# A change to a kernel

A Trainium2 kernel in raw Bass. Each change is traced through the code before it is run; then its result is given, and at the end why.

## The inputs

From the reference program:

~~~python
kernel_name = 'mk_gnn_preln_d2_gnn_r8_1e8d78'
~~~

The reference program's inputs, by name, type and shape:

~~~text
x: float32 [3750, 256]
src: int32 [120000]
dst: int32 [120000]
edge_type_8: int32 [120000]
L0_gnn_conv_weights: float32 [8, 4, 256, 64]
L0_gnn_attn_l: float32 [8, 4, 64]
L0_gnn_attn_r: float32 [8, 4, 64]
L0_gnn_h_bias: float32 [256]
L1_gnn_basis: float32 [4, 256, 256]
L1_gnn_comp: float32 [8, 4]
L1_gnn_loop_w: float32 [256, 256]
L1_gnn_h_bias: float32 [256]
L1_gnn_ln_gamma: float32 [256]
L1_gnn_ln_beta: float32 [256]
~~~

## The kernel

This version passes the check below. Parts that the changes do not touch are left out, as marked.

~~~python
from contextlib import ExitStack
import concourse.bass as bass
import numpy as np
from concourse import mybir
N, E, D, NREL, NH, HD = 3750, 120000, 256, 8, 4, 64
NB = 30
TAIL = N - (NB - 1) * 128
PAIRS = (E + NB * 255) // 256
CH = 2 * PAIRS
G = 32
KT = -(-CH // 128)
PAD = KT * 128 - CH
GROUPS = [(PAD, G - PAD)] + [(k, G) for k in range(G, KT * 128, G)]
SLOTS = E // 128 + NB
TWOS = (SLOTS - NB) // 2 * 2
END1 = G + TWOS
# ... lines 17 to 22 stand in the diff
PARTS = (slice(0, 112), slice(112, ER))
EP = E + 128
ROW0 = D + NH
WIDE = NREL * (ROW0 + NH)
CW = 424
FAR = 1048576.0
NEG = -1e30
CUT = 1e31
BIG = float(2.0**100)
F32, I32, BF16, FR = mybir.dt.float32, mybir.dt.int32, mybir.dt.bfloat16, mybir.dt.float32r
UPPER = -4096
ND = 5
CUTS = 15
SIGNS = 21
TURN = 25
EASED = 15
ALU = mybir.AluOpType
ACT = mybir.ActivationFunctionType
AX = mybir.AxisListType.X
VE, SE, SYE = mybir.EngineType.DVE, mybir.EngineType.Activation, mybir.EngineType.SP
def program(nc, x, src, dst, et, w0, al, ar, hb0, basis, comp, loopw, hb1, gam, bet, out):
    tab0 = nc.dram_tensor("tab0", [NB * 128 * NREL, ROW0], F32).ap()
    tab1 = nc.dram_tensor("tab1", [NB * 128 * NREL, D], F32).ap()
    w1d = nc.dram_tensor("w1d", [128, 2, 2048], F32).ap()
    xn = nc.dram_tensor("xn", [NB, 128, D], F32).ap()
    tab1p = tab1.rearrange("(q r) f -> q (r f)", r=NREL)
    sdst = nc.dram_tensor("sdst", [EP, 1], F32).ap()
    skey = nc.dram_tensor("skey", [EP, 1], F32).ap()
    okey = nc.dram_tensor("okey", [E], F32).ap()
    place = nc.dram_tensor("place", [N, 1], F32).ap()
    dlt = nc.dram_tensor("dlt", [KT * 128, 128], BF16).ap()
    typ = nc.dram_tensor("typ", [KT * 128, 128], BF16).ap()
    qd = nc.dram_tensor("qd", [KT * 128, 127], F32).ap()
    maskd = nc.dram_tensor("maskd", [6, KT, 4, 4, G], F32).ap()
    rtot = nc.dram_tensor("rtot", [ER], F32).ap()
    ctx = ExitStack()
    with ctx:
        def sb(name, shape, dt=F32):
            return ctx.enter_context(nc.sbuf_tensor(name, shape, dt))
        def sem(name):
            return ctx.enter_context(nc.semaphore(name))
        def over(name, shape, dt, at):
# ... lines 65 to 68 left out
        ACC = sb("ACC", [128, NB * ROW0])
        z_at = nc.sbuf_base
        Z = sb("Z", [128, 2 * G * ROW0])
# ... lines 72 to 79 left out
        OHZ = sb("OHZ", [128, 2 * G * 128])
        OH = OHZ.rearrange("p (s k d) -> p s k d", s=2, d=128)
        ERB = ACC[:, 6656:6656 + NB * 32]
        DLB = OHZ[:, G * 128:].bitcast(BF16).rearrange("p (s k e) -> p s k e", s=2, e=128)
# ... lines 84 to 98 left out
        IDX = sb("IDX", [128, 130])
        before, ident, after = IDX[:, 0:128], IDX[:, 1:129], IDX[:, 2:130]
# ... lines 101 to 120 left out
        MT = ACC[:, 5632:7680]
# ... lines 122 to 156 left out
        ERG = sb("ERG", [128, G // 2, 96], BF16)
# ... lines 158 to 170 left out
        EV = sb("EV", [128, G * 4])
        E2 = sb("E2", [128, G * 4])
# ... lines 173 to 201 left out
        PB = [ctx.enter_context(nc.psum_tensor(f"PB{i}", [128, 512], F32)) for i in range(8)]
# ... lines 203 to 205 left out
        def sort_if_needed(e):
# ... lines 207 to 212 left out
            def chain(s, base):
                done = [0]
                def link(ins):
                    ins.then_inc(s, 1)
                    done[0] += 1
                    hold(s, base + done[0])
                return link, done
# ... lines 220 to 225 left out
            def piece(i, second):
                link, done = chain(q_c[second], i * (28 if second else 26))
                e.dma_start(di, dst[bass.ds(i * ER, ER)].rearrange("(p o) -> p o", o=1)).then_inc(q_l[second], 16)
                e.dma_start(dr, dst[bass.ds(i * ER, ER)].rearrange("(o q) -> o q", o=1).to_broadcast([ER, ER]))\
                    .then_inc(q_l[second], 16)
                if second:
                    e.dma_start(key, okey[bass.ds(i * ER, ER)].rearrange("(p o) -> p o", o=1)).then_inc(q_l[second], 16)
                hold(q_l[second], (i + 1) * (48 if second else 32))
                e.indirect_dma_start(cnt, None, place, bass.IndirectOffsetOnAxis(ap=di, axis=0)).then_inc(q_g[second], 16)
# ... lines 235 to 247 left out
                e.indirect_dma_start(place, bass.IndirectOffsetOnAxis(ap=qn[:, 0:1], axis=0), new, None,
                                     bounds_check=N - 1, oob_is_err=False).then_inc(q_s[second], 16)
                if second:
                    link(e.tensor_tensor(pos, cnt, rank, ALU.add))
                    link(e.tensor_copy(qn[:, 1:2], pos))
                    at = bass.IndirectOffsetOnAxis(ap=qn[:, 1:2], axis=0)
# ... lines 254 to 257 left out
                assert done[0] == (28 if second else 26), done
            with e.If(e.value_load(flag[0:1, 0:1], min_val=0, max_val=E) > 0):
                link, done = chain(q_a, 0)
# ... lines 261 to 302 left out
        s_sr, s_pair, s_add, s_acc, s_o1, s_ge, s_pl = (
            sem(f"s_{n}") for n in ("sr", "pair", "add", "acc", "o1", "ge", "pl"))
# ... lines 305 to 330 left out
        NG = len(GROUPS)
# ... lines 332 to 334 left out
        NPAIR = CH // 2
        NUNIT = len(UNITS)
# ... lines 337 to 350 left out
        def pair_no(g, q):
            return (GROUPS[g][0] - PAD) // 2 + q
        def units_before(k):
            return sum(a < k for a, n in UNITS)
        def units_of(g):
            k0, n = GROUPS1[g]
            return range(units_before(k0), units_before(k0 + n))
# ... lines 358 to 363 left out
        def scored(g, half):
            return sum(halves(i) for i in range(g)) + half + 1
        def all_scored(g):
            return scored(g, halves(g) - 1)
        def mask_loads(g):
            return 1 if GROUPS[g][1] == G else 4
# ... lines 370 to 377 left out
        def landed(layer, g, k):
            if layer == 0:
                return d_fe[g % 2][0], sum(16 * GROUPS[i][1] for i in range(g % 2, g + 1, 2))
            before = sum(16 * GROUPS[i][1] for i in range(g % 2, NG, 2)) if k == 0 else 0
            return d_fe[g % 2][k], before + sum(16 * (part(i, c) == k) for i in range(g % 2, g + 1, 2) for c in range(GROUPS1[i][1])
                                               if not absent(GROUPS1[i][0] + c))
        def part(g, c):
            return c // 4 if g == len(GROUPS1) - 1 else c // 8
        def absent(k):
            return k < UNITS[0][0]
        def rows0(g):
            return FE[:, g % 2, 0:GROUPS[g][1], :]
        def rows1(g, k):
            return FE[:, g % 2, k, 0:D]
        def added_by(g):
            return NPAIR + units_before(GROUPS1[g][0] + GROUPS1[g][1])
        def finished_in(g):
            return g - 4
        def product_of(r, j):
            return 5 * NB + (5 * r if r < finished_in(NG - 1) else 4 * r + finished_in(NG - 1)) + j + 1
        def own_product(r):
            return product_of(r, 4) if r < finished_in(NG - 1) else product_of(NB, 0) + r - finished_in(NG - 1)
        def moved(r, j):
            return 3 * NB + 4 * r + j + 1
        LATE = finished_in(NG - 1)
        def flip_bank(r):
            return PB[4 if r >= LATE else 1]
        def quarter_bank(r, j):
            return PB[2 + j % 2 if r >= LATE else (0, 6, 7, 1)[j]]
        def own_bank(r):
            return PB[2 + r - LATE if r >= LATE else 0]
        def flipped(r):
            return HTL[max(r - LATE, 0)]
        def block_rows(e, engine, r, t):
            if r == NB - 1:
                return t[full:full + min(128, t.shape[0] - full)]
            at = nc.values_load_multi_w_load_instructions(
                nbi[0:1, r:r + 1], engines=[engine], min_val=0, max_val=(NB - 2) * 128, skip_runtime_bounds_check_because=
                "the table of ranks holds the numbers of blocks 0 to NB - 2, times 128")[1]
            return t[bass.ds(at[0], 128)]
        class Order:
            def __init__(self, own):
                self.own, self.count, self.past = own, {}, []
            def of(self, s=None):
                s = s or self.own
                self.count[s.num] = n = self.count.get(s.num, 0) + 1
                self.past = [(s, n), *self.past[:1]]
                return s, 1
            def last(self, k=1):
                return self.past[k - 1]
        def head_rows(n):
            return (lambda t: t.rearrange("p (h k) -> p h k", h=4),
# ... lines 430 to 438 stand in the diff
            return t.rearrange("p (r f) -> p r f", f=D)
        def heads(t):
            return t[:, :, 0:NREL * ROW0].rearrange("p c (r f) -> p c r f", f=ROW0)[:, :, :, D:ROW0]
        def stores(b):
            return 16 * (b // 2)
        def by_chunk(t):
            return t.rearrange("(t p) -> p t", p=128)
        ctx.enter_context(nc.allow_non_contiguous_dma(reason="columns of at most 125 words"))
        block = ctx.enter_context(nc.Block())
        @block.sync
        def _(sp):
            def load_x(i):
                a, b = XS[i]
                sp.dma_start(X[:, a:b, :], x[a * 128:b * 128, :].rearrange("(b p) f -> p b f", p=128)).then_inc(d_x[i], 16)
            load_x(0)
            for j in range(4):
                n = slice(512 * j, 512 * j + 512)
                sp.dma_start(W0[:, :, n], w0.rearrange("(c p) n -> p c n", p=128)[:, :, n]).then_inc(d_w[j], 16)
            load_x(1)
            for a, t in enumerate((al, ar)):
                sp.dma_start(ALR[a], t.rearrange("(o r) h d -> o (r h d)", o=1).to_broadcast([128, 2048])).then_inc(d_a[a], 16)
            def load_behind(b):
                if b == 0:
                    load_x(2)
                if b == 1:
                    for p in PARTS:
                        sp.dma_start(DN.bitcast(I32)[p, :], dst.rearrange("(p c) -> p c", c=EC)[p, :]).then_inc(d_e[0], 16)
                        sp.dma_start(SN.bitcast(I32)[p, :], src.rearrange("(p c) -> p c", c=EC)[p, :]).then_inc(d_e[1], 16)
                if b == 2:
                    for p in PARTS:
                        sp.dma_start(TN.bitcast(I32)[p, :], et.rearrange("(p c) -> p c", c=EC)[p, :]).then_inc(d_e[3], 16)
                if b in (4, 8):
                    load_x(3 + b // 8)
                if b == 9:
                    sp.dma_start(X[0:TAIL, NB - 1, :], x[full:N, :]).then_inc(d_x[5], 16)
                if b in (16, 28):
                    c = b // 28
                    sp.wait_ge(s_w1p, c + 1)
                    sp.dma_start(w1d[:, c, :], (PRD, W0[:, 0, :])[c]).then_inc(d_w1, 16)
            to = tab0.rearrange("(b p r) f -> b p r f", p=128, r=NREL)
            for b in range(NB):
                if b == ND - 1:
# ... lines 481 to 500 left out
                width = D if b < ND else ROW0
                sp.dma_start(to[b][:, :, 0:width], ST[:, b % 2, :, 0:width]).then_inc(d_tab[b % 2], 16)
# ... lines 503 to 524 left out
            def load_targets(g):
                k0, n = GROUPS[g]
                sp.dma_start(DLB[:, g % 2, 0:n, :].rearrange("p k e -> p (k e)"),
                             dlt[k0:k0 + n, :].rearrange("(o k) e -> o (k e)", o=1).to_broadcast([128, n * 128])
                             ).then_inc(d_dlb[g % 2], 16)
            def load_types(g):
                k0, n = GROUPS[g]
                a = -(-n // 8)
                sp.dma_start(TY[0:32 * a, g % 2, 0:128 * n // a],
                             typ[k0:k0 + n, :].rearrange("(a k) e -> a (k e)", a=a).unsqueeze(1).to_broadcast([a, 32, 128 * n // a])
                             ).then_inc(d_ty[g % 2], 16)
            def load_masks(g):
                k0, n = GROUPS[g]
                w = 4 // mask_loads(g)
                for h in range(0, 4, w):
                    sp.dma_start(MK[:, :, n * h:n * h + n * w],
                                 maskd[:, k0 // 128, k0 % 128 // G, h:h + w, k0 % G:k0 % G + n].rearrange("(o i) h k -> o i (h k)", o=1)).then_inc(d_gm, 16)
            def load_steps(g):
                k0, n = GROUPS[g]
                sp.dma_start(QQ[0:4 * n, 1:128],
                             qd[k0:k0 + n, :].unsqueeze(0).to_broadcast([4, n, 127])).then_inc(d_gq, 16)
# ... lines 546 to 623 left out
        def _(pool):
# ... lines 625 to 655 left out
                pool.wait_ge(d_a[c], 16)
            for i in range(8):
                a, c, u = i // 4, i // 2 % 2, i % 2
                n = slice(1024 * u, 1024 * u + 1024)
                if i > 1:
                    pool.wait_ge(s_fr, i - 1)
                pool.tensor_tensor(PRD[:, n], W0[:, c, n], ALR[a][:, n], ALU.mult).then_inc(*o.of(s_fm))
            pool.wait_ge(d_b, 32)
            pool.wait_ge(d_m, 16)
            pool.wait_ge(s_wh, 8)
            pool.wait_ge(s_fr, 8)
            def relation_weights(c, relations):
                for r in relations:
                    w = (PRD, W0[:, 0, :])[c][:, 256 * r:256 * r + 256]
                    pool.tensor_scalar(w, BAS[:, c, 0, :], cmp_[:, 4 * r:4 * r + 1], None, ALU.mult).then_inc(*o.of())
                    for b in range(1, 4):
                        pool.wait_ge(*o.last())
                        pool.tensor_scalar(MT[:, 512:768], BAS[:, c, b, :], cmp_[:, 4 * r + b:4 * r + b + 1],
                                           None, ALU.mult).then_inc(*o.of())
                        pool.wait_ge(*o.last())
                        pool.tensor_tensor(w, w, MT[:, 512:768], ALU.add).then_inc(
                            *o.of(s_w1p if r == NREL - 1 and b == 3 else None))
            relation_weights(0, range(NREL))
            relation_weights(1, range(3))
            pool.wait_ge(s_flag, 1)
            pool.wait_ge(d_key, 8 * 16)
            sort_if_needed(pool)
            relation_weights(1, range(3, 5))
            pool.wait_ge(s_off, 1)
            for t in range(KT):
                at = bass.IndirectOffsetOnAxis(ap=offi[:, t:t + 1], axis=0)
                pool.indirect_dma_start(TD[:, t, :], None, sdst, at).then_inc(d_off, 16)
                pool.indirect_dma_start(TK[:, t, :], None, skey, at).then_inc(d_off, 16)
            relation_weights(1, range(5, NREL))
            def fetch(layer, g, tab, width):
                k0, n = (GROUPS, GROUPS1)[layer][g]
                for k in range(n):
                    if layer == 0 and g >= 2:
                        if k % 4 == 0:
                            pool.wait_ge(s_pair, min(pair_no(g - 2, k // 2 + 2), pair_no(g - 1, 0)))
                        if k == 4:
                            pool.wait_ge(s_es, g)
# ... lines 698 to 704 stand in the diff
                    to = FE[:, g % 2, k, 0:width] if layer else rows0(g)[:, k, :]
                    pool.indirect_dma_start(to, None, tab, at).then_inc(d_fe[g % 2][part(g, k) * layer], 16)
            pool.wait_ge(s_mm, 5 * NB)
            pool.wait_ge(s_ev, 3 * NB)
            pool.wait_ge(s_kt, VISITS)
            pool.wait_ge(d_el, 16 * ND)
            pool.wait_ge(d_w1, 32)
            for i in range(2):
                pool.wait_ge(d_tab[i], 16 * (NB // 2 + 2 * i))
            for g in range(NG):
                fetch(0, g, tab0, ROW0)
            pool.wait_ge(s_es, NG)
            for t in range(KT):
                at = bass.IndirectOffsetOnAxis(ap=offi1[:, t:t + 1], axis=0)
                pool.indirect_dma_start(TD[:, t, :], None, sdst, at).then_inc(d_off, 16)
                pool.indirect_dma_start(ERM[:, 128 * t:128 * t + 128], None, skey, at).then_inc(d_off, 16)
            pool.wait_ge(d_off, 16 * 4 * KT)
            pool.tensor_tensor(TD[:, :, :], TD[:, :, :], lo1[:, :].unsqueeze(2).to_broadcast([128, KT, 128]),
                               ALU.subtract).then_inc(*o.of(s_loc))
            for j in range(4):
                pool.wait_ge(d_st[j], 16 * NB)
            pool.wait_ge(s_ki, 2)
            for g in range(len(GROUPS1)):
                fetch(1, g, tab1, D)
        @block.vector
        def _(dv):
            o = Order(o_dve)
            dv.memset(X[:, NB - 1, :], 0.0).then_inc(*o.of(s_zero))
            dv.memset(nxi[:, :], 1 << 20).then_inc(*o.of(s_zero))
            dv.wait_ge(s_const, 1)
            dv.tensor_copy(idb[:, :], ident[:, :]).then_inc(*o.of())
            dv.tensor_copy(pid[:, 0:1], kid[:, 0:1]).then_inc(*o.of())
            dv.wait_ge(*o.last())
            dv.tensor_scalar(pid[:, 1:2], pid[:, 0:1], 28, 2, ALU.bitwise_and, ALU.logical_shift_right).then_inc(*o.of())
            dv.wait_ge(*o.last())
            dv.tensor_scalar(pid[:, 0:1], pid[:, 0:1], 99, None, ALU.bitwise_and).then_inc(*o.of())
            dv.wait_ge(*o.last())
            dv.tensor_copy(own[:, :], pid[:, :]).then_inc(*o.of())
            dv.wait_ge(*o.last())
            dv.tensor_scalar(pick[:, :], key16[:, :], own[:, 0:1], None, ALU.is_equal).then_inc(*o.of(s_pick))
            def norm_scale(a, b, no):
                dv.wait_ge(*o.last())
# ... lines 747 to 800 left out
            def units_first():
# ... lines 802 to 818 left out
                on(dv.tensor_scalar(end61[:, twos], inc[:, :], float(G), None, ALU.add))
                on(dv.tensor_tensor(nbf[:, :], inc[:, :], bse[:, :], ALU.subtract))
                on(dv.tensor_scalar(bse[:, :], bse[:, :], float(G), None, ALU.add))
# ... lines 822 to 828 left out
                for i, end in ((0, UNITS[0][0]), (NB + 1, G), (ENT - 1, FAR)):
# ... lines 830 to 870 left out
                on(dv.tensor_scalar(unit_at[:, 64:64 + G], PB[5][0:KT, 384:384 + G], float(ROW0), None, ALU.mult))
# ... lines 872 to 921 left out
            def edge_counts():
# ... lines 923 to 930 left out
                dv.tensor_scalar(i, i, G - 1, None, ALU.bitwise_and).then_inc(*o.of())
# ... lines 932 to 936 left out
                dv.tensor_scalar(MC[:, 1, :], MA[:, 1, :], G - 1.0, None, ALU.is_lt).then_inc(*o.of())
# ... lines 938 to 1031 left out
            def masks():
# ... lines 1033 to 1067 left out
                dv.tensor_copy(MR, PB[5][0:48, 384:512].rearrange("p (g k) -> p g k", g=4).unsqueeze(2)
                               .to_broadcast([48, 4, 4, G])).then_inc(*o.of(s_mr))
# ... lines 1070 to 1113 left out
                    last_columns(b)
                elif b == ND - 1:
                    for k in range(ND):
                        last_columns(k)
                if b == 3:
                    first_norm(3)
                elif b > 3 and b + 5 < NB:
                    first_stats(b + 5)
                if b > 3 and b % 3 == 0 and b + 3 < NB:
                    norm_scale(b + 3, b + 6, 4 + (b - 3) // 3)
                if b >= ND - 1:
                    next(counts, None)
            for _ in counts:
                pass
            masks()
            dv.wait_ge(s_tl, NB)
            for i in range(3):
                dv.wait_ge(*o.last())
                dv.tensor_copy(ER3[:, i, :], ERB).then_inc(*o.of(s_er if i == 2 else None))
                if i < 2:
                    dv.wait_ge(*o.last())
                    dv.tensor_tensor(ERB, ERB, ER3[:, i, :], ALU.subtract).then_inc(*o.of())
            dv.wait_ge(s_mm, 5 * NB)
            dv.wait_ge(s_hi, NB)
            dv.wait_ge(s_w1p, 2)
            dv.wait_ge(*o.last())
            dv.memset(ACC[:, :], 0.0).then_inc(*o.of(s_acc))
            places = {}
            def load_places(g):
                k0, n = GROUPS[g]
                at = nc.values_load_multi_w_load_instructions(
                    b260[k0 // 128:k0 // 128 + 1, k0 % 128 // 2:(k0 % 128 + n) // 2], engines=[VE],
                    min_val=0, max_val=(NB - 1) * ROW0, skip_runtime_bounds_check_because=
                    "the number of the block is clamped to NB - 1 on the chip")[1]
                for i, v in enumerate(at):
                    places[pair_no(g, i)] = v
            def load_units(units):
                k0, n = UNITS[units[0]]
                a = k0 % 128 // 2 if n == 2 else 64 + k0
                at = nc.values_load_multi_w_load_instructions(
                    unit_at[k0 // 128:k0 // 128 + 1, a:a + len(units)], engines=[VE],
                    min_val=0, max_val=(NB - 1) * ROW0, skip_runtime_bounds_check_because=
# ... lines 1156 to 1166 stand in the diff
                dv.wait_ge(d_ty[g % 2], 16 * (g // 2 + 1))
                for i in range(0, 128 * min(n, 8), 512):
                    dv.wait_ge(s_sc, scored(g, i // 512))
                    dv.scalar_tensor_tensor(ERM[0:rows_, i:i + min(512, 2 * w - i)], TY[0:rows_, g % 2, i:i + min(512, 2 * w - i)], own[0:rows_, 1:2],
                                            PB[2 + i // 512][0:rows_, 0:min(512, 2 * w - i)], ALU.is_equal, ALU.mult).then_inc(*o.of(s_ty))
            def onehot0(g, c):
                k0, n = GROUPS[g]
                w = min(8, n - c)
                if g and g < NG - 1:
                    dv.wait_ge(s_pair, min(pair_no(g - 1, c // 2 + 4), pair_no(g, 0)))
                dv.tensor_tensor(OH[:, slot0(g), c:c + w, :], DL[:, k0 + c:k0 + c + w].unsqueeze(2).to_broadcast([128, w, 128]),
                                 (iob[:, :] if c and g == NG - 1 else lanes).unsqueeze(1).to_broadcast([128, w, 128]), ALU.is_equal).then_inc(*o.of(s_oh))
            def scale_rows(g, c):
                s, n = g % 2, GROUPS[g][1]
                w = min(8, n - c)
                f = rows0(g)[:, c:c + w, 0:D].rearrange("p k (h d) -> p k h d", h=4)
                weights = PB[5][:, 256:256 + 4 * n].rearrange("p (h k) -> p k h", h=4)[:, c:c + w, :]
                dv.wait_ge(*o.last(2))
                dv.tensor_tensor(f, f, weights.unsqueeze(3).to_broadcast([128, w, 4, HD]),
                                 ALU.mult).then_inc(*o.of(s_sr))
            def attend(g):
                k0, n = GROUPS[g]
                R, s = 4 * n, g % 2
                hk, first, final = head_rows(n)
                et_, etr = PB[4][0:R, 0:128], PB[4][0:R, 127::-1]
                qf, qb = QQ[0:R, 0:128], QQ[0:R, 128:0:-1]
                ga, gb, mf, mb, co, gr = (MK[:, i, 0:R] for i in range(6))
                dv.wait_ge(*landed(0, g, 0))
                dv.wait_ge(s_es, g + 1)
                dv.tensor_tensor(EV[:, 0:R].rearrange("p (h k) -> p k h", h=4), rows0(g)[:, :, D:ROW0],
                                 PB[4][:, 128:128 + R].rearrange("p (k h) -> p k h", h=4), ALU.add).then_inc(*o.of())
                dv.wait_ge(*o.last())
                dv.scalar_tensor_tensor(E2[:, 0:R], EV[:, 0:R], 0.2, EV[:, 0:R], ALU.mult, ALU.max).then_inc(*o.of(s_e2))
                dv.wait_ge(d_gm, 16 * sum(mask_loads(i) for i in range(g + 1)))
                dv.tensor_tensor(cgv, first(mf), sp4[:, :], ALU.add).then_inc(*o.of())
                dv.wait_ge(*o.last(2))
                dv.tensor_tensor(g0, first(gr), sp4[:, :], ALU.add).then_inc(*o.of())
                dv.wait_ge(*o.last(2))
                dv.memset(final(CF[:, 1, 0:R]), -CUT).then_inc(*o.of())
                yield
                dv.wait_ge(d_gq, 16 * (g + 1))
                dv.wait_ge(s_et, g + 1)
# ... lines 1209 to 1267 left out
            def rescale(g):
                at = places[pair_no(g, 0)]
                a = ACC[:, bass.ds(at, D)].rearrange("p (h d) -> p h d", h=4)
                den = ACC[:, bass.ds(dv.snap(at + D, min_val=D, max_val=(NB - 1) * ROW0 + D), 4)]
# ... lines 1272 to 1275 left out
            def finish(r):
                s = r % 2
                no = FIN + r
                a = ACC[:, ROW0 * r:ROW0 * r + D].rearrange("p (h d) -> p h d", h=4)
                sums = H0[:, 0, :]
                dv.wait_ge(*o.last())
                dv.tensor_scalar(dn4[:, s, :], ACC[:, ROW0 * r + D:ROW0 * (r + 1)], 1e-30, None, ALU.max).then_inc(*o.of())
                dv.wait_ge(*o.last())
                dv.reciprocal(rc4[:, s, :], dn4[:, s, :]).then_inc(*o.of())
                dv.wait_ge(*o.last())
                dv.tensor_tensor(sums.rearrange("p (h d) -> p h d", h=4), a,
                                 rc4[:, s, :].unsqueeze(2).to_broadcast([128, 4, HD]), ALU.mult).then_inc(*o.of())
                if r == 0:
                    dv.wait_ge(d_hb, 16)
                dv.wait_ge(*o.last())
                dv.tensor_tensor(sums, sums, HB0[:, :], ALU.add).then_inc(*o.of())
                dv.wait_ge(d_xb[s], 16 * (r // 2 + 1))
                dv.wait_ge(*o.last())
                dv.tensor_tensor(XB[:, s, :], XB[:, s, :], sums, ALU.add).then_inc(*o.of(s_xn))
                dv.wait_ge(*o.last())
                dv.bn_stats(st6[:, r, :], XB[:, s, :]).then_inc(*o.of())
                dv.wait_ge(*o.last())
                dv.bn_aggr(mv[:, r, :], st6[:, r, :]).then_inc(*o.of())
                dv.wait_ge(*o.last())
                dv.tensor_scalar(ve[:, r:r + 1], mv[:, r:r + 1, 1], 1e-5, None, ALU.add).then_inc(*o.of(s_ve))
                yield
                dv.wait_ge(s_sd, no)
                dv.reciprocal(rs[:, r:r + 1], sd[:, r:r + 1]).then_inc(*o.of())
                dv.wait_ge(*o.last())
                dv.scalar_tensor_tensor(nmr[:, r:r + 1], mv[:, r:r + 1, 0], -1.0, rs[:, r:r + 1], ALU.mult,
                                        ALU.mult).then_inc(*o.of(s_nm))
            lanes, shift, gamma = PB[5][:, 384:512], PB[0][:, 0:256], PB[5][:, 0:256]
            dv.wait_ge(*o.last())
            dv.tensor_copy(lanes, iob[:, :]).then_inc(*o.of())
            dv.wait_ge(*o.last())
            types(0)
            load_places(0)
            onehot0(0, 0)
            for g in range(NG):
                k0, n = GROUPS[g]
                q0 = pair_no(g, 0)
                begun, before = (added_ahead(g - 1), GROUPS[g - 1][1] // 2) if g else (0, 0)
                steps = attend(g)
                next(steps)
                next(steps)
                if g == NG - 1:
# ... lines 1322 to 1338 stand in the diff
                if g + 1 < NG:
                    next(norm, None)
                for c in range(8, n, 8):
                    scale_rows(g, c)
                    if c == 8 and g + 1 < NG:
# ... lines 1344 to 1352 stand in the diff
                    for c in range(8, n, 8):
                        onehot0(g, c)
                    onehot0(g + 1, 0)
                    load_places(g + 1)
                if g == NG - 2:
# ... lines 1358 to 1367 stand in the diff
                for _ in finish(r):
                    pass
            for i in range(2):
                dv.wait_ge(s_pt, VISITS + i + 1)
                dv.tensor_copy(KI[:, 512 * i:512 * i + 512], PB[6 + i][:, :]).then_inc(*o.of(s_ki))
# ... lines 1373 to 1379 stand in the diff
            dv.wait_ge(*o.last())
            dv.wait_ge(s_kt, VISITS + 2)
            dv.tensor_copy(lanes, iob[:, :]).then_inc(*o.of())
            dv.tensor_copy(shift, rows[:, 3, :]).then_inc(*o.of())
            dv.tensor_copy(gamma, rows[:, 2, :]).then_inc(*o.of())
            dv.wait_ge(*o.last())
            onehot(0)
            onehot(1)
            def stats(a, b):
                for r in range(a, b):
                    dv.wait_ge(s_ge, r + 1)
                    dv.wait_ge(*o.last())
                    dv.bn_stats(st6[:, r, :], ACC[:, ROW0 * r:ROW0 * r + D]).then_inc(*o.of())
                    dv.wait_ge(*o.last())
                    dv.bn_aggr(mv[:, r, :], st6[:, r, :]).then_inc(*o.of())
                dv.wait_ge(*o.last())
                dv.tensor_scalar(ve[:, a:b], mv[:, a:b, 1], 1e-5, None, ALU.add).then_inc(*o.of(s_ve))
            def scaled(a, b, no):
                dv.wait_ge(s_sd, no)
                dv.wait_ge(*o.last())
                dv.reciprocal(rs[:, a:b], sd[:, a:b]).then_inc(*o.of())
                for r in range(a, b):
                    t = ACC[:, ROW0 * r:ROW0 * r + D]
                    dv.wait_ge(*o.last())
                    dv.scalar_tensor_tensor(t, t, mv[:, r, 0:1], gamma, ALU.subtract, ALU.mult).then_inc(*o.of())
                    dv.wait_ge(*o.last())
                    dv.scalar_tensor_tensor(X[:, r, :], t, rs[:, r:r + 1], X[:, r, :], ALU.mult, ALU.add).then_inc(*o.of(s_pl))
            dv.wait_ge(s_own, NB)
            for g in range(len(GROUPS1)):
                units = units_of(g)
# ... lines 1410 to 1416 stand in the diff
                    dv.tensor_tensor(X[:, g, :], X[:, g, :], shift, ALU.add).then_inc(*o.of())
                if g + 2 < len(GROUPS1):
                    onehot(g + 2)
                for i, (a, b, ready, at, then) in enumerate(ENDS):
                    if g == then:
                        scaled(a, b, FIN + NB + i)
                    if g == at:
                        stats(a, b)
            for i, (a, b, ready, at, then) in enumerate(ENDS):
                if at is None:
                    stats(a, b)
                if then is None:
                    scaled(a, b, FIN + NB + i)
        @block.scalar
        def _(ac):
            o = Order(o_act)
            def root(a, b, no):
                ac.wait_ge(s_ve, no)
                ac.activation(sd[:, a:b], ve[:, a:b], ACT.Sqrt).then_inc(*o.of(s_sd))
            def relu(b):
                ac.wait_ge(s_nm, norm_of(b))
                if b > 1:
                    ac.wait_ge(s_tr, b - 1)
                ac.activation(H[:, b % 2, :], X[:, b, :], ACT.Relu, bias=nmr[:, b:b + 1],
                              scale=rs[:, b:b + 1]).then_inc(*o.of(s_h))
            def upper(b):
                ac.wait_ge(s_hm, b + 1)
                if reuses_hx(b):
                    ac.wait_ge(s_mm, product_no(b - 2, 4))
                ac.activation(hx_of(b, 0), H0[:, b % 2, :], ACT.Copy).then_inc(*o.of(s_hi))
            def columns(b, j):
                s = b % 2
                ac.wait_ge(s_mm, product_no(b, j))
                if b > 1:
                    ac.wait_ge(d_tab[s], stores(b))
                if b >= ND:
                    ac.activation(STF[:, s, CW * j:CW * j + CW], PB[j][:, 0:CW], ACT.Copy).then_inc(*o.of(s_ev))
                else:
                    ac.activation(ST[:, s, 2 * j:2 * j + 2, 0:D], PB[j][:, :].rearrange("p (r f) -> p r f", r=2),
                                  ACT.Copy).then_inc(*o.of(s_ev))
            root(0, 2, 1)
            for b in range(2):
# ... lines 1459 to 1515 left out
            def stage(g):
                k0, n = GROUPS[g]
                at = nc.values_load_multi_w_load_instructions(
                    b32[k0 // 128:k0 // 128 + 1, k0 % 128 // 2:(k0 % 128 + n) // 2], engines=[SE],
# ... lines 1520 to 1523 left out
                for q in range(n // 2):
                    ac.activation(ERG[:, q, :].rearrange("p (i r) -> p i r", i=3), ER3[:, :, bass.ds(at[q], 32)],
# ... lines 1526 to 1531 left out
            def move_own(r):
                ac.wait_ge(s_mm, own_product(r))
                ac.activation(ACC[:, ROW0 * r:ROW0 * r + D], own_bank(r)[:, 0:D], ACT.Copy).then_inc(*o.of(s_own))
# ... lines 1535 to 1553 left out
            for g in range(NG):
                k0, n = GROUPS[g]
# ... lines 1556 to 1582 left out
            ac.wait_ge(s_oh, batch_no(NG - 1, G))
# ... lines 1584 to 1589 left out
            for i, (first, end, ready, at, then) in enumerate(ENDS):
                ac.wait_ge(s_add, added_by(ready))
                for r in range(first, end):
                    t = ACC[:, ROW0 * r:ROW0 * r + D]
# ... lines 1594 to 1596 left out
        def _(pe):
# ... lines 1598 to 1600 left out
                    pe.wait_ge(s_lo, b - 1)
                to = PB[6 + b % 2]
                pe.transpose(to[:, 0:128], H[:, b % 2, 0:128], ident[:, :])
                pe.transpose(to[:, 128:256], H[:, b % 2, 128:256], ident[:, :]).then_inc(s_tr, 1)
            def product(upper, lower, to, parts):
                for i, hx in enumerate((upper, lower)):
                    for c in range(2):
                        for u in range(2 - i):
                            last = pe.matmul(to, hx[:, 128 * c:128 * c + 128], parts[u](c),
                                             start=(i == 0 and c == 0 and u == 0), stop=(i == 1 and c == 1))
                last.then_inc(s_mm, 1)
            def columns(b, j):
                if b == 0:
                    pe.wait_ge(s_wh, 2 * j + 2)
                    pe.wait_ge(s_wx, 2 * j + 2)
                if b == ND and j == 0:
                    pe.wait_ge(s_wh, 11)
                    pe.wait_ge(s_wx, 11)
                if j == 0:
                    pe.wait_ge(s_hi, b + 1)
                    pe.wait_ge(s_lo, b + 1)
                if b and j == 0:
                    pe.wait_ge(s_e0, b)
                elif j == 4:
                    pe.wait_ge(s_tl, b)
                elif b:
                    pe.wait_ge(s_ev, 3 * (b - 1) + j)
                if b < ND:
                    n, parts = 512, [lambda c, w=w: features(w[:, c, :], j) for w in (WH, WX)]
                else:
                    n = min(CW, WIDE - CW * j)
                    parts = [lambda c, w=w: w[:, c, CW * j:CW * j + n] for w in (WH, WX)]
                product(hx_of(b, 0), hx_of(b, 1), PB[j][:, 0:n], parts)
            def rest(b):
                if b == 0:
                    pe.wait_ge(s_wh, 9)
                    pe.wait_ge(s_wx, 9)
                else:
                    pe.wait_ge(s_tl, b - 1)
                product(hx_of(b, 0), hx_of(b, 1), PB[4 + b % 2][:, 0:64], [lambda c, w=w: w[:, c, :] for w in (weh, wex)])
            pair = 0
            def weigh(g, k, n, width, slot):
# ... lines 1643 to 1656 stand in the diff
            for b in range(NB):
                columns(b, 0)
                columns(b, 1)
                if 0 < b < NB - 1:
                    flip(b + 1)
                if b == CUTS + 6:
                    pe.wait_ge(s_bkc, 1)
                    pe.transpose(PB[5][0:KT, 256:384], bkc[:, :], ident[:, :])
                    pe.transpose(PB[5][0:KT, 384:512], blc[:, :], ident[:, :]).then_inc(s_bt, 1)
                columns(b, 2)
                columns(b, 3)
                if b >= ND:
                    columns(b, 4)
                elif b == ND - 1:
                    for k in range(ND):
                        rest(k)
                if b == CUTS:
                    pe.wait_ge(s_cn, 1)
                    pe.wait_ge(s_sg, 1)
                    pe.matmul(PB[5][:, 256:288], ones[0:ER, :], cnp[0:ER, 0:32], start=True, stop=True).then_inc(s_cs, 1)
                if 0 <= b - TURN < VISITS:
                    v = b - TURN
                    pe.wait_ge(s_loc, 1)
                    pe.wait_ge(d_off, 16 * 2 * KT)
                    if v:
                        pe.wait_ge(s_kt, v)
                    else:
                        pe.wait_ge(s_blk, 1)
                    for i in range(2):
                        pe.transpose(PB[5][:, 128 * i:128 * i + 128], TL[:, 2 * v + i, :], ident[:, :])
                    for i in range(2):
                        last = pe.transpose(PB[5][:, 256 + 128 * i:384 + 128 * i], TK[:, 2 * v + i, :], ident[:, :])
                    last.then_inc(s_pt, 1)
                if b == NB - 1:
                    pe.wait_ge(s_bkc, 2)
                    pe.wait_ge(s_kt, VISITS)
                    pe.transpose(PB[5][0:KT, 384:512], bkc[:, :], ident[:, :]).then_inc(s_bt, 1)
            def scores(g, half):
                k0, n = GROUPS[g]
                if half == 0:
                    pe.wait_ge(s_eg, g + 1)
                    if g == 0:
                        pe.wait_ge(s_ev, 3 * NB)
                        pe.wait_ge(s_tl, NB)
                for m in (2 * half, 2 * half + 1):
                    for a in range(-(-n // 8)):
# ... lines 1703 to 1705 left out
                        for i in range(3):
                            last = pe.matmul(PB[2 + half][32 * a:32 * a + 32, 256 * (m % 2):256 * (m % 2) + 256],
# ... lines 1708 to 1732 left out
            def flip_block(r):
                pe.wait_ge(s_h, NB + r + 1)
                if r < LATE:
                    pe.wait_ge(s_add, pair_no(r + 4, 1))
# ... lines 1737 to 1739 left out
            def block_products(r):
# ... lines 1741 to 1743 left out
                for j in range(4):
                    if r < LATE and j < 3:
                        pe.wait_ge(s_add, pair_no(r + 4, j + 2))
# ... lines 1747 to 1774 left out
            pe.matmul(PB[5][:, 256:256 + KT], before, dl, start=True, stop=False)
# ... lines 1776 to 1783 left out
            for half in range(halves(0)):
                scores(0, half)
            select(0)
            pe.wait_ge(s_acc, 1)
            for g in range(NG):
                k0, n = GROUPS[g]
# ... lines 1790 to 1830 left out
            pe.wait_ge(s_add, NPAIR)
# ... lines 1832 to 1839 left out
            for g in range(len(GROUPS1)):
                pe.wait_ge(s_o1, g + 1)
                for u in units_of(g):
                    k, n = UNITS[u]
                    if u == units_of(g)[0] or part(g, k % G) != part(g, k % G - 1):
                        pe.wait_ge(*landed(1, g, part(g, k % G)))
                    weigh(g, k % G, n, D, g % 2)
# ... lines 1847 to 1864 left out
~~~

## The check

Each version is built for the chip and then run in the instruction-level simulator with its race detector on. The run must end, and the outputs must be finite and agree with the reference within bounds. A version can fail by a data race, a semaphore race, a deadlock, NaN or inf, wrong values, a read of memory that it has not written, or a refusal by the build. The simulator fills memory that was never written with NaN and refuses most reads of bytes that still belong to an earlier tile. The race detector takes semaphore waits and drains, with what follows from them, as order. Queue order serves between TensorE's matmuls and transposes, except in the row-tile case below; on another engine it does not order a compute instruction's write after an earlier compute instruction's read, whatever the distance. It also counts as data races, when nothing orders them, two engines on one PSUM bank and 32-partition quadrant, reads included; two matmuls from different row tiles of one tiling mode into one bank and quadrant; and two Pool instructions in which different Q7 cores both read or both write the same 16 partitions, the cores being counted from each operand's start partition. A wait on an engine's compute instruction covers its earlier compute instructions. Most reads of SBUF or PSUM bytes last written under another tensor's name are refused, padding included.

## Change 1, to the kernel above

~~~diff
--- before.py
+++ after.py
@@ -17,6 +17,8 @@
 GROUPS1 = [(k, min(G, END1 - k)) for k in range(0, END1, G)]
 UNITS = [(k, 1) for k in range(G - (SLOTS - TWOS), G)] + [(k, 2) for k in range(G, END1, 2)]
 ENT = 2 * NB + 3
+PLACES = 12
+TOLD = 4
 ENDS = [(3 * i, 3 * i + 3, 3 * i + 4, 3 * i + 5, 3 * i + 6) for i in range(8)] + [
     (24, 26, 27, 28, 29), (26, 27, 29, 29, None), (27, NB, 30, None, None)]
 ER, EC = 125, 960
@@ -430,9 +432,14 @@
                     lambda t: t.rearrange("p (h k) -> p h k", h=4)[:, :, 0],
                     lambda t: t.rearrange("p (h k) -> p h k", h=4)[:, :, n - 1])
         cgv, g0, m0, fz, fe, fm = (g4[:, i, :] for i in range(6))
-        rings = (6, 7, 1, 0), (6, 7, 1, 2, 3)
+        rings = (6, 7, 1, 0), (6, 7, 1, 2, 3, 4)
         def bank(p):
-            return PB[rings[0][p % 4] if p < NPAIR else rings[1][(p - NPAIR) % 5]]
+            return PB[rings[0][p % 4]]
+        def place1(u):
+            half = D * (u % 2)
+            return PB[rings[1][u % PLACES // 2]][:, half:half + D]
+        def told(n):
+            return NPAIR + -(-n // TOLD)
         def features(t, j):
             return t[:, 2 * ROW0 * j:2 * ROW0 * (j + 1)].rearrange("p (r f) -> p r f", f=ROW0)[:, :, 0:D]
         def two(t):
@@ -698,7 +705,7 @@
                         elif k == 24:
                             pool.wait_ge(s_sc, scored(g, 0))
                     if layer and k % 8 == 0 and g >= 2:
-                        pool.wait_ge(s_pair, NPAIR + units_before(k0 - 2 * G + k + (16 if g == len(GROUPS1) - 1 else 8)))
+                        pool.wait_ge(s_pair, told(units_before(k0 - 2 * G + k + (16 if g == len(GROUPS1) - 1 else 8))))
                     if layer and absent(k0 + k):
                         continue
                     at = bass.IndirectOffsetOnAxis(ap=KI[:, k0 + k:k0 + k + 1], axis=0)
@@ -1156,11 +1163,17 @@
                     "the number of the block comes from a table of 0 to NB - 1 on the chip")[1]
                 for u, v in zip(units, at):
                     places[u] = v
-            def add(i, width, done):
+            def add(i, width):
                 a = ACC[:, bass.ds(places[i], width)]
                 previous = o.last()
-                dv.wait_ge(s_pair, done + i + 1)
-                dv.tensor_tensor(a, a, bank(done + i)[:, 0:width], ALU.add).wait_op(*previous, "sem-ge").then_inc(*o.of(s_add))
+                dv.wait_ge(s_pair, i + 1)
+                dv.tensor_tensor(a, a, bank(i)[:, 0:width], ALU.add).wait_op(*previous, "sem-ge").then_inc(*o.of(s_add))
+            def add1(u):
+                a = ACC[:, bass.ds(places[u], D)]
+                previous = o.last()
+                if u % TOLD == 0:
+                    dv.wait_ge(s_pair, told(u + 1))
+                dv.tensor_tensor(a, a, place1(u), ALU.add).wait_op(*previous, "sem-ge").then_inc(*o.of(s_add))
             def types(g):
                 n = GROUPS[g][1]
                 rows_, w = 32 * -(-n // 8), 64 * min(n, 8)
@@ -1322,17 +1335,17 @@
                     onehot0(g, 24)
                 cut = cuts(g)
                 for q in range(begun, min(cut[0], before)):
-                    add(q0 - before + q, ROW0, 0)
+                    add(q0 - before + q, ROW0)
                 next(steps)
                 for q in range(cut[0], min(cut[1], before)):
-                    add(q0 - before + q, ROW0, 0)
+                    add(q0 - before + q, ROW0)
                 next(steps)
                 for q in range(cut[1], min(cut[2], before)):
-                    add(q0 - before + q, ROW0, 0)
+                    add(q0 - before + q, ROW0)
                 next(steps, None)
                 scale_rows(g, 0)
                 for q in range(cut[2], before):
-                    add(q0 - before + q, ROW0, 0)
+                    add(q0 - before + q, ROW0)
                 if g:
                     rescale(g)
                 norm = finish(finished_in(g)) if finished_in(g) >= 0 else iter(())
@@ -1344,9 +1357,9 @@
                         next(norm, None)
                     if c == 8 or g == NG - 1:
                         for q in range(3 * (c // 8 - 1), 3 * (c // 8)):
-                            add(q0 + q, ROW0, 0)
+                            add(q0 + q, ROW0)
                     elif c == 16:
-                        add(q0 + 3, ROW0, 0)
+                        add(q0 + 3, ROW0)
                 if g + 1 < NG:
                     types(g + 1)
                 if g + 1 < NG:
@@ -1358,10 +1371,10 @@
                     for q in range(added_in_turn(g), added_ahead(g)):
                         if q in (7, 9):
                             onehot0(NG - 1, 8 * (q // 2 - 2))
-                        add(q0 + q, ROW0, 0)
+                        add(q0 + q, ROW0)
             next(norm, None)
             for q in range(added_in_turn(NG - 1), GROUPS[NG - 1][1] // 2):
-                add(pair_no(NG - 1, q), ROW0, 0)
+                add(pair_no(NG - 1, q), ROW0)
                 if q == added_in_turn(NG - 1):
                     next(norm, None)
             for r in range(LATE + 1, NB):
@@ -1373,7 +1386,7 @@
             def onehot(g):
                 k0, n = GROUPS1[g]
                 if g >= 2:
-                    dv.wait_ge(s_pair, NPAIR + units_before(k0 - G))
+                    dv.wait_ge(s_pair, told(units_before(k0 - G)))
                 dv.tensor_tensor(OH[:, g % 2, 0:n, :], DL[:, k0:k0 + n].unsqueeze(2).to_broadcast([128, n, 128]),
                                  lanes.unsqueeze(1).to_broadcast([128, n, 128]), ALU.is_equal).then_inc(*o.of(s_o1))
             dv.wait_ge(d_rows, 2 * 16)
@@ -1410,7 +1423,7 @@
                 for i in range(0, len(units), 16):
                     load_units(units[i:i + 16])
                     for u in units[i:i + 16]:
-                        add(u, D, NPAIR)
+                        add1(u)
                 if g < NB:
                     if g == 0:
                         dv.wait_ge(d_back, 6 * 16)
@@ -1643,14 +1656,15 @@
                 nonlocal pair
                 if 4 <= pair < NPAIR:
                     pe.wait_ge(s_add, pair - 3)
-                if pair >= NPAIR + 5:
-                    pe.wait_ge(s_add, pair - 4)
-                p = bank(pair)[:, 0:width]
+                if pair >= NPAIR + PLACES:
+                    pe.wait_ge(s_add, pair - PLACES + 1)
+                p = bank(pair)[:, 0:width] if pair < NPAIR else place1(pair - NPAIR)
                 for i in range(n):
                     rows_ = rows1(g, k + i) if width == D else rows0(g)[:, k + i, :]
                     last = pe.matmul(p, OH[:, slot, k + i, :], rows_, start=(i == 0), stop=(i == n - 1))
-                last.then_inc(s_pair, 1)
                 pair += 1
+                if pair <= NPAIR or (pair - NPAIR) % TOLD == 0 or pair == NPAIR + NUNIT:
+                    last.then_inc(s_pair, 1)
             pe.wait_ge(s_const, 1)
             flip(0)
             flip(1)
~~~

### Trace

1. The hunks in order.
- Constants `PLACES = 12`, `TOLD = 4`.
- `rings[1]` grows to `(6, 7, 1, 2, 3, 4)`, so `PB[4]` joins. `bank` serves layer 0 only. `place1(u)` gives half a bank, columns `D * (u % 2)` onward, of `PB[rings[1][u % 12 // 2]]`. `told(n) = NPAIR + ceil(n / 4)`.
- Pool `fetch`: the `s_pair` wait for `FE` reuse goes through `told`.
- `add` loses `done`; new `add1(u)` reads `place1(u)`, writes `ACC`, waits on `s_pair` when `u % 4 == 0`, increments `s_add`.
- Three hunks drop the argument `0` from the layer 0 `add` calls.
- `onehot`: the `s_pair` wait for `OH` reuse goes through `told`.
- The layer 1 loop calls `add1(u)`.
- `weigh`: the layer 1 wait on `s_add` becomes `pair - PLACES + 1`, the output is `place1`, and `s_pair` rises once per four units and on the last.

2. Numbers. `PAIRS = (120000 + 7650) // 256 = 498`, `CH = 996`, `NPAIR = 498`. `SLOTS = 937 + 30 = 967`, `TWOS = 937 // 2 * 2 = 936`, `END1 = 968`. `UNITS` holds singles for k = 1..31 (31 units, u = 0..30) and pairs for k = 32, 34, ..., 966 (468 units), so `NUNIT = 499`. `GROUPS1` has 31 groups, the last `(960, 8)`. `units_before(32 * g) = 31 + 16 * (g - 1)` for g ≥ 1.

3. Layer 0. `bank(p)` returns `rings[0][p % 4]` as before for p < 498, and `add` with `done = 0` is the same instruction. In `weigh`, `pair += 1` now comes first, and `pair <= NPAIR` holds for new values 1..498, so every layer 0 pair still increments. Nothing changes there.

4. Does `s_pair` count what the waits expect? In layer 1 the increment follows unit u when `(u + 1) % 4 == 0`, or u = 498. After unit 3 the value is 499, after unit 495 it is 498 + 124 = 622, after unit 498 it is 623. `add1(0)` waits for `told(1) = 499`, units 0..3 done. `add1(4)` waits for 500, units 0..7. `add1(496)` waits for `told(497) = 498 + 125 = 623`, reached by the last unit. The Trainium skill, "TensorE: Matmul & The Clock Gate", states that matmuls start and end in program order, so an increment on the fourth unit covers the three before it. `add1(u)` for `u % 4 != 0` stands behind the wait of its batch on the same queue. The counts agree.

5. Same bytes reused. `place1(u)` and `place1(u - 12)` are the same columns. For `pair = NPAIR + u` with u ≥ 12, `pe.wait_ge(s_add, pair - PLACES + 1)` asks for `498 + u - 11` adds, which is `add1(0)` to `add1(u - 12)`. The reader of those exact bytes is finished. The byte-level reuse closes on that line.

6. Accumulation bits. Unit 2m+1 starts with `start=(i == 0)` in the bank that holds unit 2m. Unit 2m's group is complete by then in TensorE order, and the start clears bits, not data. The two groups are never open together, so the values are unharmed.

7. Can TensorE write a bank while VectorE reads its other half? Placement by hand: u = 0, 1 in `PB[6]`; 2, 3 in `PB[7]`; 4, 5 in `PB[1]`; 6, 7 in `PB[2]`; 8, 9 in `PB[3]`; 10, 11 in `PB[4]`; 12, 13 in `PB[6]` again.
- Forward direction: a batch of four covers two whole banks, and the batch wait covers both halves of each. `add1(0)` reads `PB[6][:, 0:256]` only after unit 1 has written `PB[6][:, 256:512]`. That direction closes.
- Reuse direction: unit 12 writes `PB[6][:, 0:256]` after `s_add >= 499`, which is `add1(0)` alone. `add1(1)` reads `PB[6][:, 256:512]` on all 128 partitions and increments `s_add` to 500. Unit 12 does not wait for 500.

8. Does another wait order unit 12 after `add1(1)`? The other TensorE waits in the loop are `pe.wait_ge(s_o1, g + 1)` and `pe.wait_ge(*landed(1, g, ...))`. Units 1 and 12 are both in group 0. `s_o1 >= 1` comes from `onehot(0)`, issued before any `add1`. `landed` waits on `d_fe`; for g = 0 the Pool `s_pair` wait is skipped by `g >= 2`, and it would follow TensorE, not the adds. In the other direction, `add1(1)` waits on `previous`, which is `add1(0)`, and on `s_pair >= 499`, units 0..3. Neither side is ordered. The Trainium skill, "PSUM — Partial Sum Buffer", states that a TensorE write and a VectorE read on one bank and quadrant collide even at disjoint columns, and that the guard belongs on the bank. The check counts this pairing as a data race.

9. The pattern repeats. For every even u ≥ 12 the wait covers `add1(u - 12)` but not `add1(u - 11)`: unit 14 against `add1(3)` in `PB[7]`, unit 250 (`250 % 12 = 10`, `PB[4]`) against `add1(239)`, unit 498 (`498 % 12 = 6`, `PB[2]`) against `add1(487)`. For odd u the wait covers u − 12, and u − 13 before it, so odd units are safe. The old code gave each unit a whole bank, where `pair - 4` covered its only reader.

10. Deadlock? `add1(u)` needs TensorE through u + 3, and unit u + 3 needs adds through u − 9. At the group edge, `add1(28)` needs unit 31, which needs `s_o1 >= 2`, issued ahead of the loop. `add1(44)` in group 1 needs unit 47 of group 2; `onehot(2)` was issued after group 0's adds and waits for `told(31) = 506`, units 0..31, where unit 31 needs adds through 19 and `onehot(1)`. `fetch(1, 2)` at k = 0 waits for `told(units_before(8)) = told(7) = 500`; at g = 3, k = 24, for `told(units_before(64)) = told(47)`, units through 47, which need only the first part of group 2, fetched earlier. No cycle shows. Rounding up only strengthens the `FE` and `OH` waits.

11. `PB[4]` in layer 1. It is `flip_bank(r)` for `r >= LATE` and holds the scores in `attend`. Unit 10 first writes it with no `s_add` wait. The TensorE lines between `pe.wait_ge(s_add, NPAIR)` and the layer 1 loop are left out, so the ordering against the last ScalarE reader cannot be traced. `lanes` and `gamma` sit in `PB[5]` and `shift` in `PB[0]`, outside the ring.

12. Legality. The matmul output is 256 fp32 columns within one bank, at byte 0 or 1024. `add1` has one PSUM input and an SBUF output. No memory is added.

13. Weighing. The counts, the byte-level reuse and the progress all hold. The bank conflict of steps 7 to 9 has no ordering on any schedule and first arises at unit 12 against `add1(1)` in `PB[6]`. The `PB[4]` entry is untraced and would be of the same kind. The forecast is a data race reported as a PSUM bank conflict.

Verdict before the run: it fails with a data race (chance of passing: 6 in 100).

### Result

The version failed with a data race.

~~~text
PsumBankConflict: PSUM bank conflict (core 0): PE WRITE(PB6) and the earlier DVE READ(PB6) both use PSUM bank 6, partitions 0-31, and nothing orders them: the earlier instruction is DVE instruction #2464 and engine PE is only synchronized with DVE instructions through #2463.
Prior Instruction I-17513 : DVE TensorTensor wait:S[s_add]>=499 out=[dt.float32@ACC_set:R[DVE_tmp_17516][[7800, 128], [1, 256]]] in=[dt.float32@ACC_set:R[DVE_tmp_17516][[7800, 128], [1, 256]], dt.float32@PB6_set+256:[[512, 128], [1, 256]]] op=AluOpType.add  update:S[s_add]++1
Current Instruction I-32480 :  PE Matmult wait:S[s_add]>=499 out=[dt.float32@PB6_set:[[512, 128], [1, 256]]] in=[dt.float32@Z_set+3380:[[16640, 128], [1, 256]], dt.float32@OHZ_set+1664:[[8192, 128], [1, 128]]] start_tensor_calc=True stop_tensor_calc=True tile_size=(128, 128) tile_position=(0, 0) 
~~~

## Trying a fix

Step 7 found it: `I-32480` is unit 12 writing `PB[6]` from column 0 after `s_add>=499`, and DVE instruction #2464, `I-17513`, is `add1(1)` reading `PB6_set+256`; PE is ordered only through #2463, `add1(0)`. The even unit must wait for both readers of its bank.

~~~diff
--- before.py
+++ after.py
@@ -1657,6 +1657,6 @@
                 if 4 <= pair < NPAIR:
                     pe.wait_ge(s_add, pair - 3)
-                if pair >= NPAIR + PLACES:
-                    pe.wait_ge(s_add, pair - PLACES + 1)
+                if pair >= NPAIR + PLACES and (pair - NPAIR) % 2 == 0:
+                    pe.wait_ge(s_add, pair - PLACES + 2)
                 p = bank(pair)[:, 0:width] if pair < NPAIR else place1(pair - NPAIR)
                 for i in range(n):
~~~

Unit 12 now waits for 500, so `add1(1)` is finished too, and unit 13 follows that wait on the same queue. The same holds for every even unit. Even u needs `add1(u - 11)`, whose batch ends at unit u - 9 at the latest, so no cycle arises. The left-out order before the first use of `PB[4]` remains a risk, though unit 10 precedes the reported unit 12 without a message. Chance of passing: 88 in 100.

The patched version passed the check.

The run confirms that the new wait on even units ends the reported conflict and that the build and the simulation complete; it was not run on a chip. The patch cures the fault. It gives up only the overlap of an even unit with the add that reads the other half of its bank. Dropping the wait of odd units loses no order. No other printed place needs mending.

## Why change 1 failed

The deciding rule is in the Trainium skill, "PSUM — Partial Sum Buffer": TensorE and VectorE must be ordered on one bank and quadrant, even at disjoint columns. Before the change each layer 1 unit had a whole bank, so `pair - 4` covered its only reader.

A chip would be harmed when the two overlap: that page reports a `PSUM_COLLISION` error and mostly wrong data for the colliding reader (not run on a chip).

The trace in hindsight. Steps 7 and 8 decided it, and both hold. Step 11 left `PB[4]` open because it depended on left-out lines. The patched version keeps `PB[4]` in `rings[1]` and passes, so that entry is ordered in the simulator. Step 10 traced sample group edges only; the patched version, with a stronger wait on even units, runs to the end. The message names one pair only; the patched line covers the later pairs of step 9 as well.

To carry over. When a change packs two matmul outputs into one PSUM bank and quadrant, check that the TensorE wait before reuse covers every earlier access of another engine to that bank and quadrant, not only the reader of the same columns.
